# A change to a kernel

A Trainium2 kernel in raw Bass. Each change is traced through the code before it is run; then its result is given, and at the end why.

## The inputs

The reference program's inputs, by name, type and shape:

~~~text
x: float32 [6250, 64]
src: int32 [206250]
dst: int32 [206250]
edge_type_8: int32 [206250]
edge_weight: float32 [206250]
L0_gnn_conv_W: float32 [4, 64, 64]
L0_gnn_conv_b: float32 [4, 64]
L0_gnn_att_W: float32 [4, 1, 128]
L0_gnn_conv_nw: float32 [4, 64]
L0_gnn_conv_nb: float32 [4, 64]
L0_gnn_hid_W: float32 [4, 64, 64]
L0_gnn_hid_b: float32 [4, 64]
L0_gnn_hid_nw: float32 [4, 64]
L0_gnn_hid_nb: float32 [4, 64]
L1_gnn_head_w: float32 [64]
L1_gnn_head_b: float32 [1]
L1_gnn_tail_w: float32 [64]
L1_gnn_tail_b: float32 [1]
L1_gnn_rel_w: float32 [8]
L2_gnn_W1_root: float32 [64, 64]
L2_gnn_W1_rel: float32 [64, 64]
L2_gnn_b1: float32 [64]
L2_gnn_W2_root: float32 [64, 64]
L2_gnn_W2_rel: float32 [64, 64]
L2_gnn_b2: float32 [64]
~~~

## The kernel

This version passes the check below. Parts that the changes do not touch are left out, as marked.

~~~python
from contextlib import ExitStack
import concourse.bass as bass
from concourse import mybir
F32 = mybir.dt.float32
BF16 = mybir.dt.bfloat16
U8 = mybir.dt.uint8
FP8 = mybir.dt.float8e4
I32 = mybir.dt.int32
U16 = mybir.dt.uint16
ALU = mybir.AluOpType
ACT = mybir.ActivationFunctionType
AX = mybir.AxisListType.X
P = 128
N = 6250
F = 64
E = 206250
NB = -(-N // P)
NP = NB * P
LAST = N - (NB - 1) * P
TT = -(-E // P)
TF = 1620
EP = P * TF
LAYERS = 4
NTYPES = 8
CH = 27
NCH = TF // CH
OR = 4
PB = 9
NBK = CH // PB
TC = 108
LO = 112
H1 = 7
H2 = 8
HI = H1 * H2
BELOW = -2.0 ** 126
MID = 40
WIN = P
KC = 64
NCHUNK = TT * P // KC
NREC = EP // KC
KCOL = -(-NREC // P)
NRB = 74
NDB = NRB // 2
UC = 8
GU = KC // UC
HC = 2 * UC
# ... lines 47 to 54 stand in the diff
CODES = 2 * -(-NDB // 8)
HALF = (NB // 2 + 1) * P
FMAX = 3.4028234e38
ONE_FP8 = 56.0
TOP = 87.0
CAP = 1.0e38
SATURATED = 6.0e37
LEAST = 1.0e-37
TINY = 1.1754944e-38
ROOF = 3.0e19
EPS = 1e-5
ALL = [(0, NB)]
PARTS = [(0, 14), (14, 28), (28, 40), (40, NB)]
BY_PART = 2 * len(PARTS) - 2
FAR = 1000000
DOWN = 2.0 ** -20
assert LO + 2 * H2 == P and LO * HI == NP and PB * HI <= 512
assert NRB * P == E // KC + N and NDB % 2 == 1 and TF % CH == 0 and TF % TC == 0 and NCH % OR == 0
def gnn(nc, x_in, src, dst, etype, eweight, conv_W, conv_b, att_W, conv_nw, conv_nb, hid_W, hid_b, hid_nw, hid_nb,
        head_w, head_b, tail_w, tail_b, rel_w, W1_root, W1_rel, b1, W2_root, W2_rel, b2, out):
    with ExitStack() as ctx:
        def sb(name, shape, dt=F32):
            return ctx.enter_context(nc.sbuf_tensor(name, shape, dt))
        def sem(name):
            return ctx.enter_context(nc.semaphore(name))
        def dram(name, shape, dt=F32):
            return nc.dram_tensor(name, shape, dt, kind="Internal").ap()
        src_pad = dram("src_pad", (EP,), I32)
        dst_pad = dram("dst_pad", (EP,), I32)
        ety_pad = dram("ety_pad", (EP,), I32)
        ew_pad = dram("ew_pad", (EP,))
        digit_rows = dram("digit_rows", (3, TF, P), U8)
        onehots = dram("onehots", (NCH, P, CH * P), U8)
        heads_d = dram("heads_d", (EP, 1))
        scans_d = dram("scans_d", (EP, 1))
        sums_d = dram("sums_d", (EP, 1))
        rowptr_d = dram("rowptr_d", (LO * HI + 16,))
        x_d = dram("x_d", (NP, F))
        rel_d = dram("rel_d", (P, TF))
        lo_d = dram("lo_d", (EP,), U8)
        hi_d = dram("hi_d", (EP,), U8)
        d16_d = dram("d16_d", (EP,), U16)
        rec_d = dram("rec_d", (NREC, 4 * KC), U8)
        adj_d = dram("adj_d", (NRB, P, NB * P), U8)
        cw_d = dram("cw_d", (2, NDB, P, 5 * P), BF16)
        pads = [(src_pad, src), (dst_pad, dst), (ety_pad, etype), (ew_pad, eweight)]
        space = sb("space", [P, 41388])
        X = sb("X", [P, NB, F])
        V = sb("V", [P, NB, F])
        arena = space[:, 0:19360]
        flats = space[:, 19360:22600].rearrange("p (a t) -> p a t", a=2)
        cont = space[:, 22600:24220]
        reset = space[:, 24220:25840]
        U = space[:, 25840:34988]
        xT = space[:, 34988:34988 + NP + WIN]
        ident = sb("ident", [P, P])
        iota_row = sb("iota_row", [P, WIN])
        iota_col = sb("iota_col", [P, 1])
        node_id = sb("node_id", [P, NB])
        ones_row = sb("ones_row", [1, P])
        starts = sb("starts", [P, NB], I32)
        ends = sb("ends", [P, NB], I32)
        heads_at = sb("heads_at", [P, HI], I32)
        table = sb("table", [P, 3, HI], BF16)
        rest = sb("rest", [P, 3, HI])
        spread = sb("spread", [P, HI])
        digit = sb("digit", [P, 1])
        is_lo = sb("is_lo", [P, 1])
        edge_of = sb("edge_of", [P, 2])
        other = sb("other", [P, 3, HI])
        gath = sb("gath", [P, NB])
        small = sb("small", [P, 6, NB])
        lastc = sb("lastc", [P, 1])
        row_a = sb("row_a", [1, P])
        row_b = sb("row_b", [1, P + 1])
        rowc = sb("rowc", [1, 4, P])
        nextc = sb("nextc", [P, 1])
        carry = sb("carry", [P, 1])
        norms = sb("norms", [P, 4, LAYERS, F])
        relw = sb("relw", [P, NTYPES])
# ... lines 135 to 158 left out
        fold = sb("fold", [P, F])
        ident_bf = sb("ident_bf", [P, P], BF16)
        VF = V[:, :, :].rearrange("p j f -> p (j f)")
# ... lines 162 to 191 left out
        A = space[:, at:at + 4 * NB * P].rearrange("p (h a s) -> p h a s", h=2, s=2 * P); at += 4 * NB * P
# ... lines 193 to 202 left out
        rowT = VF[:, 0:4 * P].rearrange("p (h x) -> p h x", h=2)
        slots2 = VF[:, 4 * P:4 * P + 4 * F].rearrange("p (h b x) -> p h b x", h=2, b=2)
        spot = VF[:, 8 * P + 4:12 * P + 4].rearrange("p (h b x) -> p h b x", h=2, b=2)
# ... lines 206 to 247 left out
        pb = [psum[:, i, :] for i in range(8)]
# ... lines 249 to 277 left out
        square_me = sem("square_me"); squared = sem("squared"); next_ready = sem("next_ready"); next_loaded = sem("next_loaded"); half_ready = sem("half_ready"); counted = sem("counted"); pe_ok = sem("pe_ok"); sp_ok = sem("sp_ok"); digits_ready = sem("digits_ready")
# ... lines 279 to 286 left out
        pair_rows = [sem("pair_rows0"), sem("pair_rows1")]; pair_psum = sem("pair_psum"); pair_step = sem("pair_step"); sums_stored = sem("sums_stored"); sums_gathered = sem("sums_gathered")
        w_kept = sem("w_kept"); codes_stored = sem("codes_stored"); w_stored = sem("w_stored"); cw_loaded = [sem("cw_loaded0"), sem("cw_loaded1")]
        hi_made = sem("hi_made"); codes_ready = sem("codes_ready"); hot_ready = sem("hot_ready")
        adj_psum = sem("adj_psum"); adj_made = sem("adj_made"); wgt_psum = sem("wgt_psum"); wgt_made = sem("wgt_made")
        mixed = sem("mixed"); rowt_ready = sem("rowt_ready"); slot_rows = sem("slot_rows"); slots_copied = sem("slots_copied")
        spot_ready = sem("spot_ready"); spotted = sem("spotted"); summed = sem("summed"); half_summed = sem("half_summed")
# ... lines 293 to 305 left out
        def _(sp):
            sp.wait_ge(padz, 2)
            for k, (pad, full) in enumerate(pads):
# ... lines 309 to 313 left out
                elif k == 3:
# ... lines 315 to 319 left out
            sp.dma_start(X[:, 0:NB - 1, :], whole).then_inc(loaded, 16)
            sp.dma_start(X[0:LAST, NB - 1, :], tail).then_inc(loaded, 16)
# ... lines 322 to 370 left out
            with sp.Fori(1, NCH // OR) as i:
                for h in range(OR):
                    sp.wait_ge(oh_made, i * OR + (h + 1 - OR))
                    sp.sem_inc(sp_ok, 1)
# ... lines 375 to 383 left out
            def pick_loads(k):
# ... lines 385 to 389 left out
                def more_loads(lo, hi):
                    with sp.Fori(lo, hi) as i:
                        for h in range(OR):
                            sp.wait_ge(pick_psum, i * OR + (k * NCH - (OR - 1 - h)))
                            sp.sem_inc(sp_ok, 1)
# ... lines 395 to 448 left out
            def store_counts(i, h, b, last=False):
                for q, (lo, hi) in enumerate(STORES):
                    sp.wait_ge(adj_made, i * (4 * GU) + ((2 * h + b + 1) * GU + (0 if last else q)))
                    sp.sem_inc(sp_ok, 1)
                    at = slice(4 * i + 2 * h + b, 4 * i + 2 * h + b + 1) if isinstance(i, int) else bass.ds(i * 4 + (2 * h + b), 1)
                    sp.dma_start(adj_d[at, :, lo * P:hi * P].rearrange("b p x -> (b p) x"),
                                 adj[:, b, lo:hi, :].rearrange("p a s -> p (a s)")).then_inc(adj_stored[b], 16)
            def pair(n, i, h, more=True):
                if n == 0:
                    store_counts(i, h, 0)
                if more:
                    sp.wait_ge(hot_ready, i * (2 * HS) + (n * NDB * HS + (h + 1) * HS))
                    sp.sem_inc(sp_ok, 1)
                    at = slice(2 * i + h + 2, 2 * i + h + 3) if isinstance(i, int) else bass.ds(i * 2 + (h + 2), 1)
                    sp.dma_start(cw[:, h, 0:codes_of[n]], cw_d[n, at, :, 0:codes_of[n]].rearrange("d p x -> (d p) x")).then_inc(cw_loaded[h], 16)
                if n == 0:
                    store_counts(i, h, 1, isinstance(i, int) and 2 * i + h == NDB - 1)
            def pairs(n):
                with sp.Fori(0, NDB // 2 - 1) as i:
# ... lines 468 to 470 left out
                pair(n, NDB // 2 - 1, 1, more=False)
                pair(n, NDB // 2, 0, more=False)
# ... lines 473 to 477 left out
            def apply_loads(n):
                for h in range(2):
                    if n == 0:
                        sp.wait_ge(adj_stored[h], 16 * len(STORES) * NDB)
                        sp.wait_ge(summed, NDB)
# ... lines 483 to 486 left out
                with sp.Fori(1, NRB // 2) as i:
                    for h in range(2):
                        sp.wait_ge(cast_act, i * 2 + (n * NRB - 1 + h))
                        sp.wait_ge(cast_dve, i * 2 + (n * NRB - 1 + h))
                        sp.sem_inc(sp_ok, 1)
                        sp.dma_start(adj8[:, h, :], adj_d[bass.ds(i * 2 + h, 1)].rearrange("b p x -> (b p) x")).then_inc(adj_loaded[h], 16)
            sp.wait_ge(x_ready, 2 * LAYERS + 3)
            sp.dma_start(x_d.rearrange("(j p) f -> p j f", p=P), X[:, :, :]).then_inc(x_stored, 16)
# ... lines 495 to 503 left out
            sp.dma_start(whole, X[:, 0:NB - 1, :]).then_inc(out_stored, 16)
            sp.dma_start(tail, X[0:LAST, NB - 1, :]).then_inc(out_stored, 16)
            sp.wait_ge(out_stored, 32)
        @block.gpsimd
        def _(pool):
# ... lines 509 to 541 left out
            def gather_chunks(out, table, each, lo=0, hi=NRB):
                for b in range(lo, hi):
                    nc.gpsimd.indirect_dma_start(out=out[:, b * each:(b + 1) * each], out_offset=None, in_=table,
                                                 in_offset=bass.IndirectOffsetOnAxis(ap=half_rec[:, b:b + 1], axis=0)).then_inc(
                                                     rec_rows if table is rec_d else weight_rows[b // 8], 16)
# ... lines 547 to 579 left out
            pool.wait_ge(summed, NDB)
# ... lines 581 to 584 left out
        def _(act):
# ... lines 586 to 594 left out
                for j in range(lo, hi, 4):
                    n = min(4, hi - j) * P
                    turned[0] += 1
                    act.wait_ge(xt_psum, turned[0])
                    nc.scalar.copy(xT[0:F, j * P:j * P + n], tb[(turned[0] - 1) % 2][0:F, 0:n]).then_inc(xt_copied, 1)
            copy_xt(0, NB)
            act.wait_ge(half_ready, 1)
            act.wait_ge(bb_copied, 4)
            for j in range(NB):
                if j >= 1:
                    act.wait_ge(counted, j)
                nc.scalar.activation(signs, base_bc, ACT.Sign, bias=gath[:, j:j + 1], scale=-1.0,
                                     accum_out=small[:, 0, j:j + 1]).then_inc(counted, 1)
            act.wait_ge(rp_copied, 1)
            nc.scalar.dma_start(rowptr_d[0:NP].rearrange("(j p) -> j p", p=P), rowbox[0:NB, 0, :]).then_inc(rp_stored, 16)
            nc.scalar.dma_start(rowptr_d[NP:NP + 1].unsqueeze(0), ones_row[0:1, 0:1]).then_inc(rp_stored, 16)
            act.wait_ge(rp_stored, 32)
            nc.scalar.dma_start(rowbox[0:NB, 1, :], rowptr_d[1:NP + 1].rearrange("(j p) -> j p", p=P)).then_inc(rp_loaded, 16)
            nc.scalar.dma_start(rowbox[0:HI, 2, 0:LO], rowptr_d[0:LO * HI].rearrange("(a p) -> a p", p=LO)).then_inc(rp_loaded, 16)
            asked = [0]
            rooted = [0]
            def square(lo, hi):
                asked[0] += 1
                act.wait_ge(square_me, asked[0])
                nc.scalar.activation(SQ[:, lo:hi, :], V[:, lo:hi, :], ACT.Square, scale=DOWN ** 0.5).then_inc(squared, 1)
            def root(lo, hi):
                rooted[0] += 1
                act.wait_ge(var_ready, rooted[0])
                nc.scalar.activation(small[:, 1, lo:hi], small[:, 0, lo:hi], ACT.Sqrt, bias=epsb[:, 0:1],
                                     scale=1.0 / F).then_inc(std_ready, 1)
            def root_all():
                square(0, NB)
                root(0, NB)
            for k in range(LAYERS):
                act.wait_ge(logit_ready, k + 1)
                nc.scalar.activation(peF, peF, ACT.Exp).then_inc(exp_ready, 1)
                if k == 1:
                    act.wait_ge(rec_rows, 16 * NRB)
                    nc.scalar.copy(lo_row.rearrange("p (b e) -> p b e", e=KC), rec_lo).then_inc(lo_rows, 1)
                    for g in range(CODES):
                        n = min(8, NDB - 8 * (g // 2)) * P
                        at = (g // 2) * 8 * P
                        act.wait_ge(code_psum, g + 1)
                        nc.scalar.copy((loT if g % 2 == 0 else hiT)[:, at:at + n], pb[g % 4].bitcast(BF16)[:, 0:n]).then_inc(code_read, 1)
                for g, part in enumerate(PARTS):
                    square(*part)
                    if g:
                        square(*PARTS[g - 1])
                    root(*part)
                    if g:
                        root(*PARTS[g - 1])
                    copy_xt(*part)
                    if g and k < LAYERS - 1:
                        copy_xt(*PARTS[g - 1])
                square(*PARTS[-1])
                root(*PARTS[-1])
                if k < LAYERS - 1:
                    copy_xt(*PARTS[-1])
            root_all()
            copy_xt(0, NB)
            act.wait_ge(logit_ready, LAYERS + 1)
            nc.scalar.activation(peF, peF, ACT.Exp).then_inc(exp_ready, 1)
            def pair(n, i, h, unit=True, mix=True, put=True):
                D = i * 2 + (n * NDB + h)
                fixed = isinstance(i, int)
                for k in range(2 * GU):
                    b, c = k // GU, (k % GU) * UC
                    if unit:
                        u = i * (4 * GU) + (n * NDB * 2 * GU + h * 2 * GU + k + 1)
                        if n == 0:
                            if k % GU == 0 and not (fixed and i == 0 and h == 0):
                                act.wait_ge(adj_stored[b], i * (32 * len(STORES)) + 16 * len(STORES) * h)
                            act.wait_ge(adj_psum, u)
                            nc.scalar.copy(adj16[:, b, :, c:c + UC],
                                           psum[:, k % 2, 0:UC * NB].rearrange("p (s a) -> p a s", a=NB)).then_inc(adj_made, 1)
                        act.wait_ge(wgt_psum, u)
                        if k == 0 and (n or not fixed or 2 * i + h > 1):
                            act.wait_ge(mixed, D - 1)
                        nc.scalar.copy(A[:, h, :, b * P:(b + 1) * P].rearrange("p a (w s) -> p w a s", w=2)[:, :, :, c:c + UC],
                                       psum[:, 2 + 2 * (k % 2):4 + 2 * (k % 2), 0:UC * NB].rearrange("p w (s a) -> p w a s", a=NB)).then_inc(wgt_made, 1)
# ... lines 675 to 681 stand in the diff
                        nc.scalar.copy(rowT[:, 1 - h, :], pb[6][:, 0:2 * P]).then_inc(rowt_ready, 1)
            def weighted_sum(n):
                pair(n, 0, 0, mix=False, put=False)
                pair(n, 0, 1, put=False)
                with act.Fori(1, NDB // 2) as i:
                    for h in range(2):
                        pair(n, i, h)
                pair(n, NDB // 2, 0)
                pair(n, NDB // 2, 1, unit=False)
                pair(n, NDB // 2 + 1, 0, unit=False, mix=False)
            act.wait_ge(scan_stored, 16 * (LAYERS + 1))
            act.wait_ge(sums_stored, 16)
            weighted_sum(0)
            root_all()
            def block_step(n, q, r, before, load=True):
                if before >= 2 or n:
                    act.wait_ge(applied, q * 4 + (n * NRB + r - 1))
                if load:
                    act.wait_ge(adj_loaded[r % 2], q * 32 + 16 * (n * (NRB // 2) + r // 2 + 1))
                    nc.scalar.copy(adjb[:, r % 2, 0:HALF], adj8[:, r % 2, 0:HALF]).then_inc(cast_act, 1)
            for n in range(2):
                if n == 0:
                    for h in range(2):
                        act.wait_ge(adj_stored[h], 16 * len(STORES) * NDB)
                copy_xt(0, NB)
                for r in range(4):
                    block_step(n, 0, r, r)
                with act.Fori(1, NRB // 4) as q:
                    for r in range(4):
                        block_step(n, q, r, 4)
                for r in range(2):
                    block_step(n, NRB // 4, r, 4)
                if n:
                    root_all()
            weighted_sum(1)
            root_all()
        @block.tensor
        def _(pe):
            pe.wait_ge(identz, 2)
            pe.wait_ge(loaded, 16 * NLOAD)
            for l in range(LAYERS):
                mm = nc.tensor.matmul(pb[4][0:F + 1, 2 * l:2 * l + 2], convw[:, l, :], attw[:, l, :], start=True, stop=True)
            for l in range(LAYERS):
                mm = nc.tensor.transpose(pb[5][0:F + 1, l * F:(l + 1) * F], hidw[:, l, :], ident[0:F, 0:F])
            for l in range(2):
                mm = nc.tensor.transpose(pb[5][0:F, (LAYERS + l) * F:(LAYERS + l + 1) * F], rootw[:, l, :], ident[0:F, 0:F])
            for l in range(2):
                mm = nc.tensor.transpose(pb[4][0:F, 128 + l * F:128 + (l + 1) * F], relsw[:, l, :], ident[0:F, 0:F])
            mm.then_inc(w_psum, 1)
            pe.wait_ge(low_ready, 1)
            for c in range(TF // TC):
                if c >= 2:
                    pe.wait_ge(low_copied, c - 1)
                nc.tensor.transpose(tb[c % 2][0:TC, 0:P], srcF[:, c * TC:(c + 1) * TC], ident[:, :]).then_inc(low_psum, 1)
            pe.wait_ge(low_copied, TF // TC)
            pe.wait_ge(rows_ready, 1)
            for g in range(4):
                nc.tensor.matmul(pb[g][:, 0:TT // 4], ones_row[0:1, :], base_f[:, g * (TT // 4):(g + 1) * (TT // 4)],
                                 start=True, stop=True).then_inc(bb_psum, 1)
            turned = [0]
            def turn(lo, hi):
                for j0 in range(lo, hi, 4):
                    turned[0] += 1
                    if turned[0] > 2:
                        pe.wait_ge(xt_copied, turned[0] - 2)
                    for j in range(j0, min(j0 + 4, hi)):
                        mm = nc.tensor.transpose(tb[(turned[0] - 1) % 2][0:F, (j - j0) * P:(j - j0 + 1) * P], X[:, j, :], ident[:, :])
                    mm.then_inc(xt_psum, 1)
                pe.wait_ge(xt_copied, turned[0])
            def transpose_x(e):
                pe.wait_ge(x_ready, e + 1 if e < 2 * LAYERS else e + 2)
                turn(0, NB)
            def blocks_in(hi):
                return HI if hi == NB else (hi * P - P) // LO + 1
            def scalars(k, lo=0, hi=NB):
                for j in range(blocks_in(lo) if lo else 0, blocks_in(hi)):
                    mm = nc.tensor.matmul(pb[5 if k else 0][:, 2 * j:2 * j + 2], xT[0:F + 1, j * LO:j * LO + P], uv[:, k, :],
                                          start=True, stop=True)
                if hi == NB:
                    mm.then_inc(pq_psum, 1)
            def part_products(k, g):
# ... lines 763 to 765 left out
                for j in range(lo, hi):
                    at = 2 * (g % 2) + (j - lo) // 8
                    mm = nc.tensor.matmul(pb[at][:, (j - lo) % 8 * F:((j - lo) % 8 + 1) * F], xT[0:F + 1, j * P:(j + 1) * P], hidT[:, k, :],
                                          start=True, stop=True)
                mm.then_inc(part_psum, 1)
            def tail_of_layer(k):
                done = 0
                for g in range(len(PARTS)):
                    if g == len(PARTS) - 1:
                        pe.wait_ge(x_ready, 2 * k + 2)
                    else:
                        done += 1
                        pe.wait_ge(part_ready, k * BY_PART + done)
                    turn(*PARTS[g])
                    part_products(k, g)
                    if g:
                        done += 1
                    if g and k < LAYERS - 1:
                        pe.wait_ge(part_ready, k * BY_PART + done)
# ... lines 785 to 790 left out
            def chunk_from(rows, h):
                for b in range(NBK):
                    for t in range(PB):
                        c = (b * PB + t) * P
                        for r in range(3):
                            mm = nc.tensor.matmul(pb[(h % 2) * NBK + b][:, t * HI:(t + 1) * HI], rows[:, h, c:c + P].bitcast(FP8),
                                                  table[:, r, :], start=(r == 0), stop=(r == 2))
                mm.then_inc(pick_psum, 1)
            def first_pick():
# ... lines 800 to 805 left out
                for phase, (lo, hi) in enumerate(PHASES):
                    with pe.Fori(lo, hi) as i:
                        for h in range(OR):
                            pe.wait_ge(oh_made, i * OR + (h + 1))
                            pe.wait_ge(pick_read, i * OR + (h - 1))
                            pe.sem_inc(pe_ok, 1)
# ... lines 812 to 823 left out
            def pick(k):
# ... lines 825 to 829 left out
                def next_chunk(i, h):
                    pe.wait_ge(oh_loaded[h], i * 16 + 16 * ((k - 1) * (NCH // OR) + 1))
                    pe.wait_ge(pick_read, i * OR + (k * NCH - 1 + h))
                    if not isinstance(i, int):
                        pe.sem_inc(pe_ok, 1)
                    chunk_from(ohr, h)
                with pe.Fori(1, MID // OR) as i:
                    for h in range(OR):
                        next_chunk(i, h)
                for h in range(2):
                    next_chunk(MID // OR, h)
                carry_row(2 * k)
                for h in range(2, OR):
                    next_chunk(MID // OR, h)
                carry_column(2 * k)
                with pe.Fori(MID // OR + 1, NCH // OR) as i:
                    for h in range(OR):
                        next_chunk(i, h)
            def carry_row(n):
                pe.wait_ge(last_ready, n + 3)
                nc.tensor.transpose(tb[0][0:1, 0:P], lastc[:, :], ident[:, :]).then_inc(row_psum, 1)
            def carry_column(n, back=0):
                pe.wait_ge(crow_ready, n + 1)
                nc.tensor.transpose(tb[1][:, 0:1], row_b[0:1, back:P + back], ident[0:1, 0:1]).then_inc(col_psum, 1)
            def carries(n, back=0):
                carry_row(n)
                carry_column(n, back)
            def products(n):
                for g in range(NMG):
                    if g >= 6:
                        pe.wait_ge(mm_read, n * NMG + g - 5)
                    for j in range(8 * g, min(8 * g + 8, NB)):
                        o = pb[g % 6][:, (j - 8 * g) * F:(j - 8 * g + 1) * F]
                        mm = nc.tensor.matmul(o, xT[:, j * P:(j + 1) * P], bothT[:, n, :], start=True, stop=True)
                    mm.then_inc(mm_psum, 1)
            def slots():
                pe.wait_ge(key_onehot, 1)
                for k in range(KCOL):
                    mm = nc.tensor.matmul(pb[5][:, 0:NRB], keylo[:, k, :], keyhi[:, k, :], start=(k == 0), stop=(k == KCOL - 1))
                mm.then_inc(key_psum, 1)
                pe.wait_ge(key_present, 1)
                nc.tensor.matmul(pb[5][:, 128:128 + NRB], upto, present, start=True, stop=True)
                nc.tensor.matmul(pb[5][:, 256:256 + NRB], every, present, start=True, stop=True).then_inc(run_psum, 1)
                pe.wait_ge(slot_ready, 1)
                nc.tensor.matmul(pb[5][:, 384:384 + NRB], ones_row[0:1, :], slot_dst[0:1, :], start=True, stop=True).then_inc(slot_psum, 1)
            def codes():
                pe.wait_ge(lo_rows, 1)
                pe.wait_ge(hi_rows, 1)
                for g in range(CODES):
                    if g >= 4:
                        pe.wait_ge(code_read, g - 3)
                    row = lo_row if g % 2 == 0 else hi_row
                    for q in range(8 * (g // 2), min(8 * (g // 2) + 8, NDB)):
                        mm = nc.tensor.transpose(pb[g % 4].bitcast(BF16)[:, (q % 8) * P:(q % 8 + 1) * P], row[:, q * P:(q + 1) * P], ident_bf[:, :])
                    mm.then_inc(code_psum, 1)
                pe.wait_ge(code_read, CODES)
            def weights():
                for q in range(NWT):
                    pe.wait_ge(weight_rows[q], 16 * (min(8 * q + 8, NRB) - 8 * q))
                    if q >= 4:
                        pe.wait_ge(wt_split, q - 3)
                    for j in range(4 * q, min(4 * q + 4, NDB)):
                        mm = nc.tensor.transpose(pb[q % 4][:, (j - 4 * q) * P:(j - 4 * q + 1) * P], wrow[:, j * P:(j + 1) * P], ident[:, :])
                    mm.then_inc(wt_psum, 1)
                pe.wait_ge(wt_split, NWT)
            pe.wait_ge(bb_copied, 4)
            transpose_x(0)
            pe.wait_ge(xt_init, 2)
            scalars(0)
            for k in range(LAYERS):
                if k == 0:
                    first_pick()
                else:
                    pick(k)
                if k == 0:
                    carries(0)
                carries(2 * k + 1)
                if k == 0:
                    slots()
                if k == 1:
                    codes()
                if k == 2:
                    weights()
                tail_of_layer(k)
            transpose_x(2 * LAYERS)
            scalars(LAYERS)
# ... lines 916 to 931 stand in the diff
                                              hi_both[:, ring, col // 2, :, col % 2], start=True, stop=True)
                    mm.then_inc(adj_psum, 1)
                if k % 2 == 0:
# ... lines 935 to 940 stand in the diff
                        for w in range(2):
                            lo, hi = KC * w, KC * w + KC
# ... lines 943 to 982 stand in the diff
            def weighted_sum(n):
                if n == 0:
                    turn_weights(0)
                    turn_weights(1)
                pair(n, 0, 0, mix=False, put=False)
                pair(n, 0, 1, put=False)
                for i in range(1, NDB // 2):
                    for h in range(2):
                        pair(n, i, h)
                pair(n, NDB // 2, 0)
                pair(n, NDB // 2, 1, unit=False)
                pair(n, NDB // 2 + 1, 0, unit=False, mix=False)
            def block_step(n, q, r, before, load=True):
                if load:
                    pe.wait_ge(cast_act, q * 4 + (n * NRB + r + 1))
                    pe.wait_ge(cast_dve, q * 4 + (n * NRB + r + 1))
                    if before >= 2 or n:
                        pe.wait_ge(row_ready, q * 4 + (n * NRB + r - 1))
                    for a in range(NB):
                        mm = nc.tensor.matmul(pb[r % 2][:, 0:3 * F].rearrange("p (k f) -> p k f", k=3), adjb[:, r % 2, a * P:(a + 1) * P],
                                              pieces[:, :, a * F:(a + 1) * F], start=(a == 0), stop=(a == NB - 1))
                    mm.then_inc(applied, 1)
                if before >= 1:
                    o = (r - 1) % 4
                    pe.wait_ge(row_ready, q * 4 + (n * NRB + r))
                    pe.wait_ge(place_ready, q * 4 + (n * NRB + r))
                    if before >= 5:
                        pe.wait_ge(merged, q * 4 + (n * NRB + r - 4))
                    nc.tensor.matmul(pb[2 + o][F:P, 0:P], rowsum[:, o % 2, :], place[:, o, :], start=True, stop=True).then_inc(placed, 1)
            def blocks(n):
                pe.wait_ge(split_ready, n + 1)
                for r in range(4):
                    block_step(n, 0, r, r)
                with pe.Fori(1, NRB // 4) as q:
                    for r in range(4):
                        block_step(n, q, r, 4 + r)
                for r in range(3):
                    block_step(n, NRB // 4, r, 5, load=r < 2)
            def acc_rows(n):
                pe.wait_ge(summed, (n + 1) * NDB)
                for g in range(NB // 7):
                    if g >= 6:
                        pe.wait_ge(at_read, n * (NB // 7) + g - 5)
                    for j in range(7):
                        mm = nc.tensor.transpose(pb[g % 6][:, j * F:(j + 1) * F], acc[0:F, (7 * g + j) * P:(7 * g + j + 1) * P],
                                                 ident[0:F, 0:F])
                    mm.then_inc(at_psum, 1)
            weighted_sum(0)
            acc_rows(0)
            for n in range(2):
                transpose_x(2 * LAYERS + 1 + n)
                blocks(n)
                pe.wait_ge(merged, (n + 1) * NRB)
                products(n)
            pe.wait_ge(x_ready, 2 * LAYERS + 5)
            weighted_sum(1)
            acc_rows(1)
        @block.vector
        def _(dve):
            count = [0]
            def link(ins):
                count[0] += 1
                ins.then_inc(link_done, 1)
                dve.wait_ge(link_done, count[0])
            nc.vector.memset(padi[:, :], 0).then_inc(padz, 1)
            nc.vector.memset(starts[:, :], FAR).then_inc(padz, 1)
            nc.vector.memset(keyd[:, :], FAR).then_inc(keyz, 1)
            nc.vector.memset(X[:, NB - 1, :], 0.0).then_inc(memz, 1)
            nc.vector.memset(prevc[:, :], -1).then_inc(memz, 1)
            nc.vector.memset(epsb[:, 0:1], EPS * DOWN).then_inc(memz, 1)
            link(nc.vector.memset(ones_row[:, :], 1.0))
            dve.wait_ge(consts, 3)
            nc.vector.tensor_scalar(ident[:, :], iota_row[:, 0:P], iota_col[:, 0:1], None, ALU.is_equal).then_inc(identz, 2)
            dve.wait_ge(loaded, 16 * NLOAD)
            nc.vector.tensor_copy(srcF, srcFi).then_inc(low_ready, 1)
            dve.wait_ge(tile_row, 16)
            nc.vector.tensor_copy(base_f, base_i).then_inc(rows_ready, 1)
            nc.vector.tensor_scalar(gath[:, :], node_id[:, :], 0.5, None, ALU.subtract).then_inc(half_ready, 1)
            link(nc.vector.tensor_copy(zF, dstFi))
            link(nc.vector.tensor_copy(prevf[:, :], prevc[:, :]))
# ... lines 1063 to 1156 left out
            def first_pick():
# ... lines 1158 to 1165 left out
                for phase, (lo, hi) in enumerate(PHASES):
                    with dve.Fori(lo, hi) as i:
# ... lines 1168 to 1199 left out
            def rmsnorm(l, which, lo, hi):
# ... lines 1201 to 1206 left out
                ins = nc.vector.tensor_tensor(X[:, lo:hi, :], v, b, ALU.add)
                ins.then_inc(x_ready if hi == NB else part_ready, 1)
            def layernorm():
# ... lines 1210 to 1214 left out
                nc.vector.tensor_tensor(X[:, :, :], V[:, :, :], bc(small[:, 3, :], 0, NB), ALU.mult).then_inc(x_ready, 1)
# ... lines 1216 to 1234 left out
            def pick(k):
                table_of(k)
                base = k * NCH
                def two_picks(i):
                    for h in range(2):
                        dve.wait_ge(pick_psum, i * 2 + (base + h + 1))
                        pick_of(slice((2 * i + h) * CH, (2 * i + h + 1) * CH) if isinstance(i, int) else bass.ds(i * (2 * CH) + h * CH, CH), h)
                with dve.Fori(0, MID // 2) as i:
# ... lines 1243 to 1249 left out
                with dve.Fori(MID // 2 + 2, NCH // 2) as i:
# ... lines 1251 to 1273 left out
            def slots():
# ... lines 1275 to 1281 left out
                link(nc.vector.tensor_tensor(fold[:, :], ident[:, 0:F], ident[:, F:P], ALU.add))
# ... lines 1283 to 1319 left out
            for k in range(LAYERS):
# ... lines 1321 to 1344 left out
                def convolved(g):
                    lo, hi = PARTS[g]
                    dve.wait_ge(ends_gathered[g], 16 * (hi - lo) * (k + 1))
                    n, r, x, v = gath[:, lo:hi], small[:, 5, lo:hi], X[:, lo:hi, :], V[:, lo:hi, :]
# ... lines 1349 to 1356 left out
                def hidden(g):
                    lo, hi = PARTS[g]
                    done = k * len(PARTS) + g + 1
                    dve.wait_ge(part_psum, done)
                    p = psum[:, 2 * (g % 2):2 * (g % 2) + 2, :].rearrange("p b x -> p (b x)")[:, 0:(hi - lo) * F].rearrange("p (j f) -> p j f", f=F)
                    nc.vector.scalar_tensor_tensor(V[:, lo:hi, :], p, 0.0, X[:, lo:hi, :], ALU.max, ALU.add).then_inc(part_read, 1)
                    dve.wait_ge(part_read, done)
# ... lines 1364 to 1375 left out
            link(nc.vector.tensor_tensor(V[:, :, :], xin, X[:, :, :], ALU.add))
# ... lines 1377 to 1397 left out
            def onehots_of_step(n, i, h, t):
                done = i * (2 * HS) + (n * NDB * HS + h * HS + t)
# ... lines 1400 to 1406 left out
                if not (isinstance(i, int) and n + i + h == 0 and t < 2):
                    dve.wait_ge(wgt_psum, i * (4 * GU) + 2 * (n * NDB * HS + h * HS + t - 1))
                nc.vector.tensor_tensor(ohhi[:, ring, :, :, :], pairs_of(cw[:, h, P + t * HC:P + (t + 1) * HC], NB), table(NB), ALU.is_equal).then_inc(hi_made, 1)
                nc.vector.tensor_tensor(ohlo[:, ring, :, :, :], pairs_of(cw[:, h, t * HC:(t + 1) * HC], P), table(P), ALU.is_equal)
                dve.wait_ge(hi_made, done + 1)
                if n == 0:
                    nc.vector.tensor_scalar(hi_both[:, ring, :, :, :], ohhi[:, ring, :, :, :], byte_of[:, 0:1], None, ALU.mult).then_inc(codes_ready, 1)
                if n == 0 and t == 0:
                    dve.wait_ge(pair_step, i * 10 + 5 * (h + 1))
# ... lines 1416 to 1418 left out
            def weights_of_pair(i, h, at):
                first = i * 10 + at
                dve.wait_ge(pair_psum, max(2, i * 2 + (at // 5 + 1)) if isinstance(i, int) else i * 2 + (at // 5 + 1))
                rest_of = w_left[:, h, 0:P]
                nc.vector.tensor_copy(rest_of, pb[6][:, (2 + h) * P:(3 + h) * P]).then_inc(pair_step, 1)
                dve.wait_ge(pair_step, first + 1)
                rest_of = rest_of.rearrange("p (t c) -> p t c", c=HC)
                parts = [cw[:, h, 2 * P:5 * P].rearrange("p (t k c) -> p t k c", k=3, c=HC)[:, :, r, :] for r in range(3)]
                nc.vector.tensor_copy(parts[0], rest_of).then_inc(pair_step, 1)
                dve.wait_ge(pair_step, first + 2)
                nc.vector.tensor_tensor(rest_of, rest_of, parts[0], ALU.subtract).then_inc(pair_step, 1)
                dve.wait_ge(pair_step, first + 3)
                nc.vector.tensor_copy(parts[1], rest_of).then_inc(pair_step, 1)
                dve.wait_ge(pair_step, first + 4)
                nc.vector.tensor_tensor(parts[2], rest_of, parts[1], ALU.subtract).then_inc(pair_step, 1)
            def pair(n, i, h, bases, unit=True, mix=True, put=True, more=True):
                D = i * 2 + (n * NDB + h)
                for t in range(HS):
                    if unit:
                        onehots_of_step(n, i, h, t)
                    if n == 0 and more and t == 0 and mix:
                        weights_of_pair(i, 1 - h, 5 * h + 5)
                    if put and t == 2:
                        dve.wait_ge(spotted, D - 1)
                        for b in range(2):
                            win = acc[0:F, bass.ds(bases[2 * h + b], P)]
                            ins = nc.vector.tensor_tensor(win, pb[7][0:F, (2 + b) * P:(3 + b) * P], win, ALU.add)
                            if b == 0:
                                ins.then_inc(half_summed, 1)
                                dve.wait_ge(half_summed, D - 1)
                            else:
                                ins.then_inc(summed, 1)
                    if mix and t == 5:
                        for b in range(2):
                            block = bass.ds(i * 4 + (2 * h - 2 + b), 1) if not isinstance(i, int) else slice(4 * i + 2 * h - 2 + b, 4 * i + 2 * h - 1 + b)
                            ins = nc.vector.tensor_scalar(spot[:, 1 - h, b, :], iota_row[:, :], slot_rel[:, block], None, ALU.is_equal)
                        ins.then_inc(spot_ready, 1)
# ... lines 1456 to 1458 left out
            def weighted_sum(n):
# ... lines 1460 to 1463 left out
                pair(n, 0, 0, None, mix=False, put=False)
                pair(n, 0, 1, None, put=False)
                with dve.Fori(1, NDB // 2) as i:
# ... lines 1467 to 1470 left out
                pair(n, NDB // 2, 0, bases, more=False)
                pair(n, NDB // 2, 1, bases, unit=False, more=False)
                bases = bases_of(NDB // 2 + 1, 2)
                pair(n, NDB // 2 + 1, 0, bases, unit=False, mix=False)
                dve.wait_ge(summed, (n + 1) * NDB)
            weighted_sum(0)
            def from_acc(n, scale):
# ... lines 1478 to 1481 left out
                for g in range(NB // 7):
# ... lines 1483 to 1487 left out
                    else:
                        nc.vector.tensor_tensor(V[:, lo:hi, :], p, X[:, lo:hi, :], ALU.add).then_inc(at_read, 1)
                dve.wait_ge(at_read, (n + 1) * (NB // 7))
                if scale:
                    link(nc.vector.tensor_tensor(V[:, :, :], V[:, :, :], X[:, :, :], ALU.add))
# ... lines 1493 to 1516 left out
            def blocks(n):
                dve.wait_ge(x_ready, 2 * LAYERS + 3 + n)
                XF = X[:, :, :].rearrange("p j f -> p (j f)")
# ... lines 1520 to 1528 left out
                with dve.Fori(1, NRB // 4) as q:
# ... lines 1530 to 1534 left out
            for u in (1, 2):
# ... lines 1536 to 1538 left out
                for g in range(NMG):
# ... lines 1540 to 1542 left out
                    x = X[:, lo:hi, :]
# ... lines 1544 to 1576 left out
~~~

## The check

Each version is built for the chip and then run in the instruction-level simulator with its race detector on. The run must end, and the outputs must be finite and agree with the reference within bounds. A version can fail by a data race, a semaphore race, a deadlock, NaN or inf, wrong values, a read of memory that it has not written, or a refusal by the build. The simulator fills memory that was never written with NaN and refuses most reads of bytes that still belong to an earlier tile.

## Change 1, to the kernel above

~~~diff
--- before.py
+++ after.py
@@ -47,8 +47,11 @@
 HS = P // HC
 PART = 4
 EVERY = PART // 4
+FIRST = 8
+SLICE = 7
+BODY = 4
 STORES = [(0, 13), (13, 25), (25, 37), (37, NB)]
-MIXED = (NB - 1) // PART * EVERY + 1
+MIXED_OF = [NB // SLICE + 1, (NB - 1) // PART * EVERY + 1]
 NWT = -(-NDB // 4)
 NOROW = 100.0
 PHASES = [(1, 5), (5, 10), (10, NCH // OR)]
@@ -675,7 +678,7 @@
                     if put and k == 0:
                         act.wait_ge(slot_rows, D - 1)
                         nc.scalar.copy(slots2[:, h, :, 0:F], pb[7][:, 0:P].rearrange("p (b x) -> p b x", b=2)).then_inc(slots_copied, 1)
-                    if mix and k == MIXED:
+                    if mix and k == MIXED_OF[n]:
                         if n or not fixed or 2 * i + h > 1:
                             act.wait_ge(slot_rows, D - 1)
                         act.wait_ge(mixed, D)
@@ -916,16 +919,21 @@
             pick(LAYERS)
             for n in range(1, 4):
                 carries(2 * LAYERS + n, back=int(n == 2))
-            def products_of_unit(n, i, h, k):
+            def products_of_unit(n, i, h, k, more=None):
                 u = i * (4 * GU) + (n * NDB * 2 * GU + h * 2 * GU + k + 1)
                 hot = i * (2 * HS) + (n * NDB * HS + h * HS + k // 2 + 1)
-                early = k if isinstance(i, int) and n + i + h == 0 else 2
+                early = k if n + i + h == 0 else 2
+                if more is not None:
+                    u = more * BODY + u
+                    hot = more * (BODY // 2) + hot
                 ring = (k // 2) % 2
                 if n == 0:
                     if k % 2 == 0:
                         pe.wait_ge(codes_ready, hot)
                     if early >= 2:
                         pe.wait_ge(adj_made, u - 2)
+                    if more is not None:
+                        pe.sem_inc(pe_ok, 1)
                     for c in range(UC):
                         col = (k % 2) * UC + c
                         mm = nc.tensor.matmul(psum[:, k % 2, c * NB:(c + 1) * NB], ohlo[:, ring, col // 2, :, col % 2],
@@ -935,6 +943,8 @@
                     pe.wait_ge(hot_ready, hot)
                 if early >= 2:
                     pe.wait_ge(wgt_made, u - 2)
+                if more is not None:
+                    pe.sem_inc(pe_ok, 1)
                 for c in range(UC):
                     col = (k % 2) * UC + c
                     for r in range(3):
@@ -943,40 +953,72 @@
                             mm = nc.tensor.matmul(psum[:, 2 + 2 * (k % 2) + w, c * NB:(c + 1) * NB], ohlo[lo:hi, ring, col // 2, :, col % 2],
                                                   ohw[lo:hi, ring, r, col // 2, :, col % 2], start=(r == 0), stop=(r == 2))
                 mm.then_inc(wgt_psum, 1)
+            def spots(n, i, h):
+                D = i * 2 + (n * NDB + h)
+                pe.wait_ge(slots_copied, D - 1)
+                pe.wait_ge(spot_ready, D - 1)
+                for b in range(2):
+                    there = pb[7][:, (2 + b) * P:(3 + b) * P]
+                    mm = nc.tensor.matmul(there[0:F, :], slots2[:, h, b, :], spot[:, h, b, :], start=True, stop=True)
+                mm.then_inc(spotted, 1)
+            def before_blocks(n, i, h):
+                D = i * 2 + (n * NDB + h)
+                if n == 0 and 2 <= D + 1 < NDB:
+                    pe.wait_ge(pair_step, 5 * (D + 1) + 1)
+                pe.wait_ge(wgt_made, i * (4 * GU) + (n * NDB * 2 * GU + h * 2 * GU))
+                if n or 2 * i + h > 1:
+                    pe.wait_ge(rowt_ready, D - 1)
+            def blocks_of_pair(h, lo, hi):
+                for a in range(lo, hi):
+                    half = F * (a % 2)
+                    mm = nc.tensor.matmul(pb[6][half:half + F, 0:2 * P], X[:, a, :], A[:, 1 - h, a, :], start=(a < 2), stop=(a >= NB - 2))
+                if hi == NB:
+                    mm.then_inc(mixed, 1)
+            def rows_of_slots(n, i, h, put):
+                D = i * 2 + (n * NDB + h)
+                pe.wait_ge(rowt_ready, D)
+                if put:
+                    pe.wait_ge(summed, D - 1)
+                for b in range(2):
+                    mm = nc.tensor.matmul(pb[7][:, b * F:(b + 1) * F], rowT[:, 1 - h, b * P:(b + 1) * P], fold[:, :], start=True, stop=True)
+                mm.then_inc(slot_rows, 1)
+            def looped_pair(n, i, h, unit=True, mix=True, put=True):
+                for k in range(FIRST):
+                    if unit:
+                        products_of_unit(n, i, h, k)
+                    if put and k == 2:
+                        spots(n, i, h)
+                    if mix and k < NB // SLICE:
+                        if k == 0:
+                            before_blocks(n, i, h)
+                        blocks_of_pair(h, k * SLICE, (k + 1) * SLICE)
+                if unit:
+                    with pe.Fori(0, (2 * GU - FIRST) // BODY) as more:
+                        for k in range(FIRST, FIRST + BODY):
+                            products_of_unit(n, i, h, k, more)
+                if mix:
+                    rows_of_slots(n, i, h, put)
+                if n == 0 and mix and 2 * i + h + 2 < NDB:
+                    turn_weights(2 * i + h + 2)
             def pair(n, i, h, unit=True, mix=True, put=True):
-                D = i * 2 + (n * NDB + h)
+                if n == 0:
+                    looped_pair(n, i, h, unit, mix, put)
+                    return
                 for k in range(2 * GU):
                     if unit:
                         products_of_unit(n, i, h, k)
                     if put and k == 2:
-                        pe.wait_ge(slots_copied, D - 1)
-                        pe.wait_ge(spot_ready, D - 1)
-                        for b in range(2):
-                            there = pb[7][:, (2 + b) * P:(3 + b) * P]
-                            mm = nc.tensor.matmul(there[0:F, :], slots2[:, h, b, :], spot[:, h, b, :], start=True, stop=True)
-                        mm.then_inc(spotted, 1)
-                    if mix and k < MIXED:
+                        spots(n, i, h)
+                    if mix and k < MIXED_OF[n]:
                         if k == 0:
-                            if n == 0 and 2 <= D + 1 < NDB:
-                                pe.wait_ge(pair_step, 5 * (D + 1) + 1)
-                            pe.wait_ge(wgt_made, i * (4 * GU) + (n * NDB * 2 * GU + h * 2 * GU))
-                            if n or not isinstance(i, int) or 2 * i + h > 1:
-                                pe.wait_ge(rowt_ready, D - 1)
+                            before_blocks(n, i, h)
                         done = (k + 1) // EVERY * PART
-                        for a in range(done - PART, min(done, NB)) if (k + 1) % EVERY == 0 else range(done, NB) if k == MIXED - 1 else ():
-                            half = F * (a % 2)
-                            mm = nc.tensor.matmul(pb[6][half:half + F, 0:2 * P], X[:, a, :], A[:, 1 - h, a, :], start=(a < 2), stop=(a >= NB - 2))
-                        if k == MIXED - 1:
-                            mm.then_inc(mixed, 1)
-                    if mix and k == MIXED + 1:
-                        pe.wait_ge(rowt_ready, D)
-                        if put:
-                            pe.wait_ge(summed, D - 1)
-                        for b in range(2):
-                            mm = nc.tensor.matmul(pb[7][:, b * F:(b + 1) * F], rowT[:, 1 - h, b * P:(b + 1) * P], fold[:, :], start=True, stop=True)
-                        mm.then_inc(slot_rows, 1)
-                    if n == 0 and k == MIXED + 1 and D + 2 < NDB:
-                        turn_weights(D + 2)
+                        if k == MIXED_OF[n] - 1:
+                            blocks_of_pair(h, done - PART if (k + 1) % EVERY == 0 else done, NB)
+                        elif (k + 1) % EVERY == 0:
+                            blocks_of_pair(h, done - PART, done)
+                    if mix and k == MIXED_OF[n] + 1:
+                        rows_of_slots(n, i, h, put)
             def turn_weights(d):
                 pe.wait_ge(pair_rows[d % 2], 32 * (d // 2 + 1))
                 nc.tensor.transpose(pb[6][:, (2 + d % 2) * P:(3 + d % 2) * P], w_pair[:, d % 2, :], ident[:, :]).then_inc(pair_psum, 1)
~~~

### Trace

1. The diff, in order.
   - Constants: `FIRST = 8`, `SLICE = 7`, `BODY = 4`; `MIXED` becomes `MIXED_OF`.
   - ScalarE: the `rowT` copy moves to `k == MIXED_OF[n]`.
   - TensorE `products_of_unit`: gains `more`, which shifts `u` and `hot`, plus `pe.sem_inc(pe_ok, 1)`. It touches PSUM banks 0 to 5, `ohlo`, `hi_both`, `ohw`.
   - TensorE `spots`, `before_blocks`, `blocks_of_pair`, `rows_of_slots`: extracted bodies touching banks 6 and 7 and `pair_step`, `wgt_made`, `rowt_ready`, `mixed`, `slot_rows`, `spotted`.
   - TensorE `looped_pair`: a new form for n = 0, with a `pe.Fori` for units 8 to 15, then `rows_of_slots`, then `turn_weights`.
   - TensorE `pair`: n = 0 goes to `looped_pair`; the n = 1 body loses its `turn_weights` line.

2. Constants. NB = 49, HC = 16, HS = 8, GU = 8, so a pair has 16 units. NRB = 74 and NDB = 37. The old `MIXED` is 48//4*1+1 = 13. `MIXED_OF` is [49//7+1, 13] = [8, 13]. Seven slices of 7 cover blocks 0 to 48 exactly, so `hi == NB` is met at k = 6 and `mixed` rises once per mixing pair.

3. Does the loop form of the units compute the same indices? `pe.Fori(0, (16-8)//4)` makes 2 trips. Trip 0 runs k = 8..11 and trip 1 stands for k = 12..15.
   - `u` gains 4 per trip, which matches 12..15.
   - `hot` gains 2 per trip: k = 8 gives k//2+1 = 5, and trip 1 gives 7 = 12//2+1.
   - The ring is (k//2)%2: 0,0,1,1 for 8..11 and the same for 12..15.
   - The bank choice `k % 2` also repeats after 4.
   - `early` for D = 0 is k, at least 8, so both waits on `u - 2` stand.
   The indices agree.

4. Is the `rowT` handshake for n = 0 still ordered? ScalarE at k = 8 waits `mixed` >= D. TensorE issues that increment at k = 6 of the same pair, before the loop. `rows_of_slots` then waits `rowt_ready` >= D after unit 15, and ScalarE can reach k = 8 because unit 8 needs only earlier units to be copied and its `codes_ready` and `hot_ready` counts. At k = 0 of the next pair ScalarE waits `slot_rows` >= D-1, raised at the end of the previous TensorE pair. `summed` >= D-1 comes from VectorE at t = 2, after `spotted`, which is raised at k = 2. No cycle appears in this part.

5. The n = 1 body. Blocks run in fours: k = 0..11 give 0..47. At k = 12, `(k + 1) % EVERY` is 0 with EVERY = 1 and done = 52, so `blocks_of_pair(h, 48, 49)` follows. That is the old range(48, 49). `rows_of_slots` stays at k = 14. In `before_blocks` the removed `not isinstance(i, int)` changes nothing, since every TensorE caller passes a Python int, in `for i in range(1, NDB // 2)` and in the direct calls.

6. `turn_weights`: which d does each version turn? The old line was `if n == 0 and k == MIXED + 1 and D + 2 < NDB: turn_weights(D + 2)`, inside the k loop and with no `mix` in it. Since 13 + 1 = 14 is below 16, it ran in every pair, D = 0 included. The new line is `if n == 0 and mix and 2 * i + h + 2 < NDB: turn_weights(2 * i + h + 2)`.
   - Before the pairs: `turn_weights(0)`, `turn_weights(1)`.
   - `pair(n, 0, 0, mix=False, put=False)`, D = 0: the old version turned 2; now `mix` is False and nothing is turned.
   - D = 1: `pair(n, 0, 1, put=False)` has mix True, so d = 3 is turned.
   - A middle pair, i = 9, h = 0: D = 18, d = 20 is turned in both versions.
   - D = 34: d = 36. D = 35 and 36 turn none.
   So d = 2 is never transposed, and `pair_psum` receives 36 increments where the old version gave 37.

7. Does anyone need the third increment, and when? VectorE calls `weights_of_pair(i, 1 - h, 5 * h + 5)` where `n == 0 and more and t == 0 and mix`. At D = 1 (i = 0, h = 1) that is `weights_of_pair(0, 0, 10)`. It begins with `dve.wait_ge(pair_psum, max(2, i * 2 + (at // 5 + 1)))`, which is max(2, 3) = 3. After `turn_weights(0)` and `turn_weights(1)` the value is 2. The only `then_inc(pair_psum, 1)` stands in `turn_weights`, so the question becomes whether TensorE reaches `turn_weights(3)`, which would raise the count to 3 (with the wrong half of bank 6).

8. TensorE in D = 1: at k = 0, after unit 0, `before_blocks(0, 0, 1)` runs. `2 <= D + 1 < NDB` holds with D + 1 = 2, so it executes `pe.wait_ge(pair_step, 11)`. `turn_weights(3)` stands after units, blocks and `rows_of_slots` of this same pair, behind that wait.

9. Can `pair_step` be 11 by then? `weights_of_pair` gives 5 increments per call. At D = 1, t = 0, `onehots_of_step` waits `pair_step` >= 5*(1+1) = 10, so the first two sets (d = 0 and d = 1) account for 10. The eleventh is the `tensor_copy` out of bank 6 in the call for d = 2, at `first` = 10, and it follows the wait on `pair_psum` >= 3. The calls for the first two sets lie in left-out lines, but the waits on `first + 1` onward fix how many increments precede this call: with `first` = 10, an extra earlier increment would break the numbering.

10. The cycle: VectorE waits `pair_psum` >= 3, holding 2; TensorE waits `pair_step` >= 11, holding 10. Each increment lies behind the other engine's wait in its own program. ScalarE then stalls as well, lacking TensorE's next units in D = 1. No schedule changes this.

11. Could something fail before D = 1? Only D = 0 runs first: units 0..7 unrolled and 8..15 in the loop. Each unit waits for ScalarE's copy two units earlier before rewriting its banks, and for `codes_ready` and `hot_ready` before reading the one-hots. Unit 0 of D = 1 waits likewise on units 14 and 15's predecessors. No new buffer is introduced, and the new matmul operands are the old slices. The `pe_ok` increments come after the waits, as in TensorE's pick loops.

12. Weighing. The missing transpose for d = 2 stops both engines in pair 1 of the first weighted sum, on every schedule. Stale weights would also follow, but the run cannot get that far. The forecast is a hang.

Verdict before the run: it deadlocks (chance of passing: 3 in 100).

### Result

The version deadlocked.

~~~text
DeadlockException: Deadlock detected!
simulate(): machine quiescent with 29 timeline(s) still parked — deadlock:
  core 0 I-13994: parked on SemWait { wait: SyncWait { sync_type: semaphore, id: 218, ant_name: Some("pair_step"), wait_mode: sem_ge_imm, wait_value: Some(11), wait_reg: None }, receive_overhead_ns: 12 }
  core 0 I-3140: parked on SemWait { wait: SyncWait { sync_type: semaphore, id: 217, ant_name: Some("pair_psum"), wait_mode: sem_ge_imm, wait_value: Some(3), wait_reg: None }, receive_overhead_ns: 8 }
  core 0 I-4089: parked on SemWait { wait: SyncWait { sync_type: semaphore, id: 229, ant_name: Some("adj_psum"), wait_mode: sem_ge_imm, wait_value: Some(18), wait_reg: None }, receive_overhead_ns: 8 }
[cut]
~~~

## Trying a fix

Steps 6 to 10 found this fault. I-13994 on `pair_step` 11 is TensorE in `before_blocks`; I-3140 on `pair_psum` 3, numbered before ScalarE's, is likely GpSimd, which waits for the same count as VectorE's `weights_of_pair`; I-4089 on `adj_psum` 18 is likely the stalled ScalarE. Pair 0 must call `turn_weights(2)`, so `mix` leaves that condition.

~~~diff
--- before.py
+++ after.py
@@ -999,5 +999,5 @@
                 if mix:
                     rows_of_slots(n, i, h, put)
-                if n == 0 and mix and 2 * i + h + 2 < NDB:
+                if n == 0 and 2 * i + h + 2 < NDB:
                     turn_weights(2 * i + h + 2)
             def pair(n, i, h, unit=True, mix=True, put=True):
~~~

Pair 0 now turns d = 2, so `pair_psum` reaches 3 before pair 1, VectorE raises `pair_step` to 11, and the total is 37 again. The extra pairs past D = 34 still turn nothing. The transpose follows the units' waits, which cover the read of d = 0. The remaining risk is the looped units, which ran only briefly so far, or the moved `rowT` copy, though their counts and bank 6 order check out. Chance of passing: 88 in 100.

The patched version passed the check.

The run confirms that the set-2 transpose was the missing increment and that the looped units and moved `rowT` copy complete under this check; the patched version was not run on a chip. The patch cures the fault and gives up no part of the change. Another place to mend would be TensorE's `weighted_sum`, with `turn_weights(2)` after `pair(n, 0, 0, mix=False, put=False)` when `n == 0`.

## Why change 1 failed

The rule comes from the code: a wait cannot be met when its only missing increment stands behind a wait that depends on it. Before the change, the condition `n == 0 and k == MIXED + 1 and D + 2 < NDB` asked for no `mix`, so pair 0 turned its set. A chip would hang too (not run): the Trainium skill's page on debugging hangs names unsatisfiable semaphore waits as a cause.

The trace in hindsight. The forecast was right, and by the right cause. Step 6 decided it by listing which sets are turned; steps 7 to 9 closed the cycle. Step 11 is false in "Each unit waits for ScalarE's copy two units earlier": with `early = k` at D = 0, units 0 and 1 wait for no copy, and only even units wait for `codes_ready` and `hot_ready`, under `if k % 2 == 0:`. Its "waits likewise on units 14 and 15's predecessors" is inexact: unit 0 of D = 1 has u = 17 and waits for 15, the copy of unit 14. Step 9 leaned on left-out lines for the first two sets; the pass of the patched version agrees with its count. ScalarE's parked wait shows that unit 0 of D = 1 ran.

To carry over. When a block moves to another place or into a helper, compare its guard term by term with the old one, and recount the increments it issues for every call that carries special flags such as `mix=False`.
